# A change to a kernel

A Trainium2 kernel in Tile for eight cores. Each change is traced through the code before it is run; then its result is given, and at the end why.

## The reference

~~~python
import numpy as np
import jax
import jax.numpy as jnp
def _softmax(x, axis=-1):
    return jax.nn.softmax(x, axis=axis)
def _gelu(x):
    return jax.nn.gelu(x, approximate=True)
def _silu(x):
    return jax.nn.silu(x)
def _sigmoid(x):
    return jax.nn.sigmoid(x)
def _layernorm(x, axis=-1, eps=1e-05):
    m = jnp.mean(x, axis=axis, keepdims=True)
    v = jnp.var(x, axis=axis, keepdims=True)
    return (x - m) / jnp.sqrt(v + eps)
def _scatter_add(tgt, idx, src, axis=0):
    return tgt.at[idx].add(src)
def _segment_sum(src, seg, n):
    return jax.ops.segment_sum(src, seg, n)
kernel_name = 'mk_seq_postln_d1_jaxref_r8_eb6085'
def setup_float32(seed: int=0):
    np.random.seed(seed)
    _w = jnp.asarray
    def _L0_attn_setup():
        import jax, jax.numpy as jnp
        import numpy as np
        MAX_DIST = 8
        GUIDANCE_WEIGHT = 0.4
        EPS_MAG = 1e-06
        EPS_COS = 1e-08
        EPS_WSUM = 1e-08
        key = jax.random.key(0)
        k1, k2 = jax.random.split(key)
        embeddings = jax.random.normal(k1, (4, 256, 128), dtype=jnp.float32)
        guidance_trajectories = jax.random.normal(k2, (64, 128), dtype=jnp.float32)
        return {'embeddings': embeddings, 'guidance_trajectories': guidance_trajectories}
    _L0_attn_in = _L0_attn_setup()
    def _L0_ffn_setup():
        import jax, jax.numpy as jnp
        import numpy as np
        B, S, D, F, E = (4, 256, 128, 512, 8)
        LN_EPS = 1e-05
        key = jax.random.key(0)
        ks = jax.random.split(key, 6)
        sc = 0.02
        return {'x': jax.random.normal(ks[0], (B, S, D), dtype=jnp.float32), 'Wr': jax.random.normal(ks[1], (D, E), dtype=jnp.float32) * sc, 'br': jnp.zeros((E,), jnp.float32), 'ln_g': jnp.ones((D,), jnp.float32), 'ln_b': jnp.zeros((D,), jnp.float32), 'W1': jax.random.normal(ks[2], (E, D, F), dtype=jnp.float32) * sc, 'b1': jnp.zeros((E, F), jnp.float32), 'W2': jax.random.normal(ks[3], (E, F, D), dtype=jnp.float32) * sc, 'b2': jnp.zeros((E, D), jnp.float32)}
    _L0_ffn_in = _L0_ffn_setup()
    _d = {'L0_attn_embeddings': _L0_attn_in['embeddings'], 'L0_attn_guidance_trajectories': _L0_attn_in['guidance_trajectories'], 'L0_ffn_Wr': _L0_ffn_in['Wr'], 'L0_ffn_br': _L0_ffn_in['br'], 'L0_ffn_ln_g': _L0_ffn_in['ln_g'], 'L0_ffn_ln_b': _L0_ffn_in['ln_b'], 'L0_ffn_W1': _L0_ffn_in['W1'], 'L0_ffn_b1': _L0_ffn_in['b1'], 'L0_ffn_W2': _L0_ffn_in['W2'], 'L0_ffn_b2': _L0_ffn_in['b2']}
    _x0 = _d['L0_attn_embeddings']
    _d['L0_attn_embeddings'] = jax.random.normal(jax.random.fold_in(jax.random.key(0), 1), (16, 256, 128), dtype=_x0.dtype)
    del _x0
    return _d
def reference_float32(L0_attn_embeddings, L0_attn_guidance_trajectories, L0_ffn_Wr, L0_ffn_br, L0_ffn_ln_g, L0_ffn_ln_b, L0_ffn_W1, L0_ffn_b1, L0_ffn_W2, L0_ffn_b2):
    def _L0_attn_ref(embeddings, guidance_trajectories):
        import jax, jax.numpy as jnp
        import numpy as np
        MAX_DIST = 8
        GUIDANCE_WEIGHT = 0.4
        EPS_MAG = 1e-06
        EPS_COS = 1e-08
        EPS_WSUM = 1e-08
        B, S, D = embeddings.shape
        W = min(MAX_DIST, S - 1)
        diffs = embeddings[:, 1:, :] - embeddings[:, :-1, :]
        pos = jnp.arange(S)[:, None]
        k = jnp.arange(W)[None, :]
        idx = pos - W + k
        valid = (idx >= 0) & (pos >= 1)
        windows = diffs[:, jnp.clip(idx, 0, S - 2), :]
        w = jnp.minimum(pos, W)
        j = k - (W - w)
        lin = jnp.where(w > 1, 0.1 + 0.9 * j / jnp.maximum(w - 1, 1), 0.1)
        pos_weights = jnp.where(valid, lin, 0.0).astype(embeddings.dtype)
        mag = jnp.linalg.norm(windows, axis=-1, keepdims=True)
        is_valid_mag = mag > EPS_MAG
        normed = jnp.where(is_valid_mag, windows / jnp.where(is_valid_mag, mag, 1.0), 0.0)
        mag_weights = jnp.tanh(mag * 2.0)
        combined = pos_weights[None, :, :, None] * mag_weights
        g_norm = jnp.linalg.norm(guidance_trajectories, axis=-1)
        a_norm = jnp.linalg.norm(normed, axis=-1)
        dots = jnp.einsum('bswd,gd->bswg', normed, guidance_trajectories)
        sims = dots / (jnp.maximum(a_norm, EPS_COS)[..., None] * jnp.maximum(g_norm, EPS_COS))
        g_weights = jax.nn.softmax(sims * 2.0, axis=-1)
        influence = jnp.einsum('bswg,gd->bswd', g_weights, guidance_trajectories)
        blended = (1.0 - GUIDANCE_WEIGHT) * normed + GUIDANCE_WEIGHT * influence
        weight_sum = jnp.maximum(combined.sum(axis=2), EPS_WSUM)
        trajectories = (blended * combined).sum(axis=2) / weight_sum
        return trajectories
    def _L0_ffn_ref(x, Wr, br, ln_g, ln_b, W1, b1, W2, b2):
        import jax, jax.numpy as jnp
        import numpy as np
        B, S, D, F, E = (4, 256, 128, 512, 8)
        LN_EPS = 1e-05
        tokens_shape = x.shape[:-1]
        xt = x.reshape(-1, x.shape[-1])
        router_logits = xt @ Wr + br
        router_probs = jax.nn.softmax(router_logits, axis=-1)
        gates = jnp.max(router_probs, axis=-1, keepdims=True)
        idx = jnp.argmax(router_probs, axis=-1)
        onehot = jax.nn.one_hot(idx, E, dtype=xt.dtype)
        mu = jnp.mean(xt, axis=-1, keepdims=True)
        var = jnp.mean(jnp.square(xt - mu), axis=-1, keepdims=True)
        xn = (xt - mu) * jax.lax.rsqrt(var + LN_EPS) * ln_g + ln_b
        h = jnp.einsum('te,td,edf->tf', onehot, xn, W1) + b1[idx]
        h = jax.nn.relu(h)
        y = jnp.einsum('te,tf,efd->td', onehot, h, W2) + b2[idx]
        y = y * gates
        return y.reshape(tokens_shape + (y.shape[-1],))
    x = L0_attn_embeddings
    x = _layernorm(x + _L0_attn_ref(x, L0_attn_guidance_trajectories), axis=-1)
    x = _layernorm(x + _L0_ffn_ref(x, L0_ffn_Wr, L0_ffn_br, L0_ffn_ln_g, L0_ffn_ln_b, L0_ffn_W1, L0_ffn_b1, L0_ffn_W2, L0_ffn_b2), axis=-1)
    return x
_drawn_inputs = setup_float32
def setup_float32(seed=0):
    import zlib
    import numpy as np
    out = dict(_drawn_inputs(seed))
    spreads = {'L0_ffn_br': (0.0, 0.376),
     'L0_ffn_ln_g': (1.0, 0.6),
     'L0_ffn_ln_b': (0.0, 0.8),
     'L0_ffn_b1': (0.0, 0.8),
     'L0_ffn_b2': (0.0, 0.463)}
    factors = {'L0_ffn_Wr': 2.717, 'L0_ffn_W1': 4.831, 'L0_ffn_W2': 3.854}
    for name, (base, spread) in spreads.items():
        noise = np.random.default_rng([zlib.crc32(name.encode()), seed]).standard_normal(out[name].shape)
        drawn = base * np.exp(spread * noise) if base else spread * noise
        out[name] = jnp.asarray(drawn.astype(out[name].dtype))
    for name, factor in factors.items():
        out[name] = (out[name] * factor).astype(out[name].dtype)
    return out
def setup_inputs():
    return {k: jnp.asarray(v).astype(jnp.bfloat16) for k, v in setup_float32(0).items()}
def reference(**inputs):
    out = reference_float32(**{k: v.astype(jnp.float32) for k, v in inputs.items()})
    return jax.tree.map(lambda v: v.astype(jnp.bfloat16), out)
~~~

## The kernel

This version passes the check below.

~~~python
import numpy as np
import ml_dtypes
from concourse import mybir
import concourse.bass as bass
from concourse.libnrt import logical_to_physical_core_id, PhysicalAddress, get_dma_mask_from_physical
F32 = mybir.dt.float32
BF = mybir.dt.bfloat16
U32 = mybir.dt.uint32
ACT = mybir.ActivationFunctionType
ALU = mybir.AluOpType
AX = mybir.AxisListType
def input_shard_spec():
    ax = ("core_a", "core_b", "hbm")
    return {"L0_attn_embeddings": (ax, None, None), "L0_ffn_W1": (ax, None, None), "L0_ffn_b1": (ax, None)}
def _consts():
    bf = ml_dtypes.bfloat16
    at = np.zeros((256, 256), np.float32)
    rs = np.ones(256, np.float32)
    for s in range(1, 256):
        w = min(s, 8)
        rs[s] = 10.0 * (w - 1) if w > 1 else 10.0
        for k in range(w):
            at[s - w + k, s] = (w - 1) + 9 * k if w > 1 else 1.0
    a = at.reshape(128, 2, 128, 2).transpose(0, 1, 3, 2).reshape(128, 512).astype(bf)
    cf = (1e-8 * rs.reshape(128, 2)).astype(np.float32)
    cf = np.concatenate([cf, np.arange(128, dtype=np.float32)[:, None], np.zeros((128, 1), np.float32)], 1)
    return a, cf
ORDER = ((0, 3, 4, 5, 2, 1, 6, 7), (0, 3, 4, 1, 5, 2, 6, 7))
UNITS = (
    ((0, 0, "A"), (0, 1, "A"), (3, 0, "A"), (3, 1, "A"), (4, 0, "A"), (4, 1, "A"), (5, 0, "A"), (5, 1, "A"),
     (1, 0, "A"), (1, 1, "A"), (2, 0, "D"), (2, 1, "A"), (6, 0, "A"), (6, 1, "D"), (7, 0, "A"), (7, 1, "A")),
    ((0, 0, "E"), (3, 0, "A"), (0, 1, "E"), (3, 1, "A"), (4, 0, "A"), (4, 1, "A"), (1, 0, "D"), (1, 1, "A"),
     (5, 0, "A"), (5, 1, "D"), (2, 0, "A"), (2, 1, "D"), (6, 0, "A"), (6, 1, "A"), (7, 0, "D"), (7, 1, "A")),
)
HOW = (
    {0: "V", 3: "V", 4: "V", 5: "Q", 1: "V", 2: "Q", 6: "P", 7: "P"},
    {0: "E", 3: "V", 4: "Q", 1: "V", 5: "P", 2: "V", 6: "P", 7: "P"},
)
AHEAD = 3
def kernel(tc, ins, outs):
    nc = tc.nc
    x, g = ins["L0_attn_embeddings"], ins["L0_attn_guidance_trajectories"]
    out = outs[0]
    V, S, T, P = nc.vector, nc.scalar, nc.tensor, nc.gpsimd
    at_np, cf_np = _consts()
    at_d = nc.inline_tensor(at_np, name="at")
    cf_d = nc.inline_tensor(cf_np, name="cf")
    E = mybir.EngineType
    with (
        tc.sbuf_pool(name="k", bufs=1) as k,
        tc.sbuf_pool(name="w", bufs=2) as w,
        tc.sbuf_pool(name="hsp", bufs=6) as hsp,
        tc.sbuf_pool(name="xmp", bufs=16) as xmp,
        tc.psum_pool(name="pa", bufs=6) as pa,
        tc.psum_pool(name="py", bufs=1) as py,
    ):
        gsb = k.tile([64, 128], BF, name="gsb")
        nc.sync.dma_start(out=gsb[:], in_=g[:, :])
        xt = k.tile([128, 2, 2, 128], BF, name="xt")
        nc.sync.dma_start(out=xt[:], in_=x.rearrange("b (p j) d -> p b j d", j=2))
        warm = k.tile([128, 2], F32, name="warm")
        wr = k.tile([128, 8], BF, name="wr")
        nc.sync.dma_start(out=wr[:], in_=ins["L0_ffn_Wr"][:, :])
        lg = k.tile([128, 2], BF, name="lg")
        nc.sync.dma_start(out=lg[:, 0:1], in_=ins["L0_ffn_ln_g"].rearrange("(p o) -> p o", o=1))
        nc.sync.dma_start(out=lg[:, 1:2], in_=ins["L0_ffn_ln_b"].rearrange("(p o) -> p o", o=1))
        w1 = k.tile([128, 512], BF, name="w1")
        nc.sync.dma_start(out=w1[:], in_=ins["L0_ffn_W1"].rearrange("o d f -> d (o f)"))
        b1 = k.tile([1, 512], BF, name="b1")
        nc.sync.dma_start(out=b1[:], in_=ins["L0_ffn_b1"][:, :])
        atb = k.tile([128, 512], BF, name="atb")
        nc.sync.dma_start(out=atb[:], in_=at_d[:])
        cf = k.tile([128, 4], F32, name="cf_sb")
        nc.sync.dma_start(out=cf[:], in_=cf_d[:])
        brb = k.tile([128, 8], BF, name="brb")
        nc.sync.dma_start(out=brb[:], in_=ins["L0_ffn_br"].rearrange("(o e) -> o e", o=1).broadcast_to([128, 8]))
        b2 = k.tile([8, 128], BF, name="b2")
        nc.sync.dma_start(out=b2[:], in_=ins["L0_ffn_b2"][:, :])
        w2 = k.tile([128, 8, 4, 128], BF, name="w2")
        for q in range(2):
            nc.sync.dma_start(out=w2[:, 4 * q:4 * q + 4], in_=ins["L0_ffn_W2"][4 * q:4 * q + 4].rearrange("e (p c) d -> p e c d", c=4))
        at = atb[:].rearrange("p (a j q) -> p a j q", a=2, j=2)
        epsr, iotap = cf[:, 0:2], cf[:, 2:3]
        ones = k.tile([128, 128], BF, name="ones")
        ident_t = k.tile([128, 128], BF, name="ident")
        shift_t = k.tile([128, 128], BF, name="shift")
        nident_t = k.tile([128, 128], BF, name="nident")
        ident, shift, nident = ident_t[:], shift_t[:], nident_t[:]
        mh = k.tile([128, 8], F32, name="mh")
        xTs = k.tile([128, 2, 2, 132], BF, name="xTs")
        xn = k.tile([128, 2, 2, 128], BF, name="xn")
        every = k.tile([128, 2, 8, 256], BF, name="every")
        junk = k.tile([128, 1024], F32, name="junk")
        gss = k.tile([64, 2], F32, name="gss")
        gn = k.tile([64, 128], BF, name="gn")
        gw = k.tile([128, 2, 72], BF, name="gw")
        gT = k.tile([128, 64], BF, name="gT")
        g4 = k.tile([64, 137], BF, name="g4")
        cw = k.tile([128, 8], F32, name="cw")
        xws = k.tile([128, 2, 2, 8], F32, name="xws")
        brf = k.tile([128, 8], F32, name="brf")
        mm = k.tile([128, 128], BF, name="mm")
        lgf = k.tile([128, 2], F32, name="lgf")
        wp = k.tile([128, 8, 512], BF, name="wp")
        wmine = k.tile([128, 512], BF, name="wmine")
        nrow = k.tile([1, 128], BF, name="nrow")
        yb = [py.tile([128, 2, 128], F32, name=f"yb{h}") for h in range(2)]
        D = [dict() for _ in range(2)]
        def warmup(n, cols=128):
            wm = pa.tile([128, 512], F32, name="wm", tag="A")
            for _ in range(n):
                T.matmul(wm[:, 0:cols], lhsT=ones[:], rhs=(ones[:] if cols == 128 else atb[:, 0:cols]), start=True, stop=True, skip_group_check=True)
        def setup():
            V.memset(ones[:], 1.0)
            V.memset(warm[:], 0.0)
            S.activation(warm[:, 1:2], warm[:, 0:1], ACT.Exp)
            P.affine_select(ident, ones[:], pattern=[[-1, 128]], compare_op=ALU.is_equal, fill=0.0, base=0, channel_multiplier=1)
            P.affine_select(shift, ones[:], pattern=[[-1, 128]], compare_op=ALU.is_equal, fill=0.0, base=-1, channel_multiplier=1)
            P.memset(mh[:], -0.5)
            P.memset(every[:, 1, 1:6, :], 0.0)
            V.tensor_scalar(nident, ident, -1.0, None, ALU.mult)
            V.memset(xTs[:, :, 0, 128:132], 0.0)
            V.memset(xn[:, :, :, 0], 1.0)
            V.memset(g4[:, 128:129], 0.0)
            V.memset(nrow[:], -1.0)
        def gss_():
            V.scalar_tensor_tensor(junk[0:64, 0:128], gsb[:], 1.0, gsb[:], ALU.mult, ALU.mult, accum_out=gss[:, 0:1])
            V.tensor_scalar(gss[:, 0:1], gss[:, 0:1], 1e-16, None, ALU.max)
            P.tensor_tensor(gss[:, 1:2], gss[:, 0:1], mh[0:64, 0:1], ALU.pow)
            V.memset(every[:, 0, 1:6, :], 0.0)
            V.tensor_copy(gw[:, 0, 64:72], wr[:])
            V.tensor_scalar(gw[:, 1, 64:72], wr[:], -1.0, None, ALU.mult)
            V.tensor_scalar(g4[:, 0:128], gsb[:], 0.4, None, ALU.mult)
        def front_pe(h):
            d = D[h]
            d["pd"] = pd = pa.tile([128, 512], F32, name="pd", tag="A")
            d["dif"] = dif = pd[:, 0:256].rearrange("p (j d) -> p j d", j=2)
            T.matmul(dif, lhsT=nident, rhs=xt[:, h], start=True, stop=False, skip_group_check=True)
            for j in range(2):
                T.matmul(dif[:, j], lhsT=(shift if j else ident), rhs=xt[:, h, 1 - j, :], start=False, stop=True, skip_group_check=True)
            d["pt"] = pt = pa.tile([128, 1024], BF, name="pt", tag="A")
            for j in range(2):
                T.transpose(pt[:, 128 * j:128 * j + 128], xt[:, h, j, :], ident)
        def front_ss(h):
            d = D[h]
            dif = d["dif"]
            d["ss"] = ss = w.tile([128, 2], F32, name="ss")
            S.activation(junk[:, 256 * h:256 * h + 128], dif[:, 0], ACT.Square, accum_out=ss[:, 0:1])
            S.activation(junk[:, 256 * h + 128:256 * h + 256], dif[:, 1], ACT.Square, accum_out=ss[:, 1:2])
            V.tensor_copy(xTs[:, h, :, 0:128], d["pt"][:, 0:256].rearrange("p (j q) -> p j q", j=2))
        def front_iv(h):
            d = D[h]
            sc = w.tile([128, 2], F32, name="sc")
            V.tensor_scalar(sc[:], d["ss"][:], 1e-19, None, ALU.max)
            d["iv"] = iv = w.tile([128, 2], F32, name="iv")
            P.tensor_tensor(iv[:], sc[:], mh[:, 0:2], ALU.pow)
        def gprep_a():
            V.tensor_scalar(gn[:], gsb[:], gss[:, 1:2], 2.0, ALU.mult, ALU.mult)
            D[0]["ptg"] = ptg = pa.tile([128, 1024], BF, name="ptg", tag="A")
            T.transpose(ptg[:, 0:64], gn[:], ident[0:64, 0:64])
            T.transpose(ptg[:, 64:128], gsb[:], ident[0:64, 0:64])
        def gprep_b():
            ptg = D[0]["ptg"]
            V.tensor_copy(gw[:, 0, 0:64], ptg[:, 0:64])
            S.mul(gw[:, 1, 0:64], ptg[:, 0:64], -1.0)
            S.copy(gT[:], ptg[:, 64:128])
        def gprep3():
            D[0]["psg"] = psg = pa.tile([128, 512], F32, name="psg", tag="A")
            T.matmul(psg[0:64, 0:8], lhsT=gT[:], rhs=wr[:], start=True, stop=True, skip_group_check=True)
            T.matmul(psg[:, 16:24], lhsT=ones[:], rhs=wr[:], start=True, stop=True, skip_group_check=True)
            for b in range(2):
                for j in range(2):
                    T.matmul(psg[:, 32 + 16 * b + 8 * j:40 + 16 * b + 8 * j], lhsT=xTs[:, b, j, 0:128], rhs=wr[:], start=True, stop=True, skip_group_check=True)
        def gprep4():
            psg = D[0]["psg"]
            V.tensor_scalar(g4[:, 129:137], psg[0:64, 0:8], 0.4, None, ALU.mult)
            V.tensor_scalar(cw[:], psg[:, 16:24], -1.0, None, ALU.mult)
            V.tensor_copy(xws[:].rearrange("p b j e -> p (b j e)"), psg[:, 32:64])
        def mprep():
            V.tensor_scalar(mm[:], ident, lgf[:, 0:1], None, ALU.mult)
            V.tensor_scalar(mm[0:1, :], nrow[:], lgf[0:1, 0:1], None, ALU.mult)
            V.tensor_copy(mm[:, 0:1], lg[:, 1:2])
        def wprep_pe():
            D[0]["pw"] = pw = pa.tile([128, 512], F32, name="pw", tag="A")
            T.matmul(pw[:], lhsT=mm[:], rhs=w1[:], start=True, stop=False)
            T.matmul(pw[:], lhsT=ident[0:1, :], rhs=b1[:], start=False, stop=True)
        def wprep_evac():
            S.copy(wmine[:], D[0]["pw"][:])
        def gather():
            with tc.collective(replica_groups=[list(range(8))], shared_outs=[wp[:]], sems=1) as cc:
                (recv,) = cc.sems
                cc.remote_dma_broadcast_einops(wp[:], wmine[:], remote_sem=recv, repeat="R p f -> S p R f")
                cc.wait_inc(recv, 16, acquire=[wp[:]])
        def attn(h):
            d = D[h]
            dif, pd, ss, iv = d["dif"], d["pd"], d["ss"], d["iv"]
            dw = pd[:, 256:272].rearrange("p (j c) -> p j c", j=2)
            po = pa.tile([128, 512], F32, name="po", tag="A")
            dots = po[:, 0:128].rearrange("p (j c) -> p j c", j=2)
            for j in range(2):
                hi = xTs[:, h, 1, 0:128] if j == 0 else xTs[:, h, 0, 1:129]
                T.matmul(dots[:, j], lhsT=hi, rhs=gw[:, 0, 0:64], start=True, stop=False, skip_group_check=True)
                T.matmul(dots[:, j], lhsT=xTs[:, h, j, 0:128], rhs=gw[:, 1, 0:64], start=False, stop=True, skip_group_check=True)
            for j in range(2):
                hi = xTs[:, h, 1, 0:128] if j == 0 else xTs[:, h, 0, 1:129]
                T.matmul(dw[:, j], lhsT=hi, rhs=gw[:, 0, 64:72], start=True, stop=False, skip_group_check=True)
                T.matmul(dw[:, j], lhsT=xTs[:, h, j, 0:128], rhs=gw[:, 1, 64:72], start=False, stop=True, skip_group_check=True)
            yield
            inv = w.tile([128, 2], F32, name="inv")
            V.scalar_tensor_tensor(inv[:], ss[:], 1e-12, iv[:], ALU.is_gt, ALU.mult)
            mag = w.tile([128, 2], F32, name="mag")
            V.tensor_tensor(mag[:], ss[:], iv[:], ALU.mult)
            nm = w.tile([128, 2], F32, name="nm")
            V.tensor_reduce(nm[:], dots, AX.X, ALU.max, negate=True)
            bi = w.tile([128, 2], F32, name="bi")
            V.tensor_tensor(bi[:], nm[:], inv[:], ALU.mult)
            c = w.tile([128, 2], F32, name="c")
            S.activation(c[:], mag[:], ACT.Tanh, scale=2.0)
            ex = w.tile([128, 2, 64], F32, name="ex")
            den = w.tile([128, 2], F32, name="den")
            for j in range(2):
                S.activation(ex[:, j], dots[:, j], ACT.Exp, bias=bi[:, j:j + 1], scale=inv[:, j:j + 1], accum_out=den[:, j:j + 1])
            yield
            cs = w.tile([128, 2], F32, name="cs")
            V.scalar_tensor_tensor(cs[:], c[:], 0.6, inv[:], ALU.mult, ALU.mult)
            cn = [w.tile([128, 137], BF, name=f"cn{j}") for j in range(2)]
            V.tensor_scalar(cn[0][:, 0:128], dif[:, 0], cs[:, 0:1], None, ALU.mult)
            S.mul(cn[1][:, 0:128], dif[:, 1], cs[:, 1:2])
            for j in range(2):
                P.tensor_copy(cn[j][:, 128:129], c[:, j:j + 1])
            yield
            rd = w.tile([128, 2], F32, name="rd")
            V.reciprocal(rd[:], den[:])
            Q = w.tile([128, 2, 64], BF, name="Q")
            for j in range(2):
                V.tensor_scalar(Q[:, j], ex[:, j], rd[:, j:j + 1], c[:, j:j + 1], ALU.mult, ALU.mult)
            if h:
                yield
            for j in range(2):
                V.tensor_scalar(cn[j][:, 129:137], dw[:, j], cs[:, j:j + 1], None, ALU.mult)
            yield
            ws = po[:, 128:130]
            for j in range(2):
                for a in range(2):
                    T.matmul(ws[:, j:j + 1], lhsT=at[:, a, j], rhs=cn[a][:, 128:129], start=(a == 0), stop=(a == 1), skip_group_check=True)
            paq = pa.tile([128, 512], F32, name="paq", tag="A")
            for a in range(2):
                T.matmul(paq[0:64, 0:256], lhsT=Q[:, a], rhs=at[:, a].rearrange("p j q -> p (j q)"), start=(a == 0), stop=(a == 1))
            aq = w.tile([64, 2, 128], BF, name="aq")
            S.copy(aq[:], paq[0:64, 0:256].rearrange("p (j q) -> p j q", j=2))
            rw = w.tile([128, 2], F32, name="rw")
            V.tensor_tensor(rw[:], ws, epsr, ALU.max)
            V.reciprocal(rw[:], rw[:])
            if h:
                yield
            pn = pa.tile([128, 512], F32, name="pn", tag="A")
            num = pn[:, 0:274].rearrange("p (j c) -> p j c", j=2)
            first = True
            for j in range(2):
                for a in range(2):
                    T.matmul(num[:, j], lhsT=at[:, a, j], rhs=cn[a][:], start=first, stop=False, skip_group_check=True)
                    first = False
            yield
            for j in range(2):
                T.matmul(num[:, j], lhsT=aq[:, j], rhs=g4[:], start=False, stop=True, skip_group_check=True)
            yield
            z = w.tile([128, 2, 128], F32, name="z")
            zw = w.tile([128, 2, 8], F32, name="zw")
            st = w.tile([128, 2, 6], F32, name="st")
            mv = w.tile([128, 2, 2], F32, name="mv")
            for j in range(2):
                V.scalar_tensor_tensor(z[:, j], num[:, j, 0:128], rw[:, j:j + 1], xt[:, h, j, :], ALU.mult, ALU.add)
            yield
            for j in range(2):
                V.bn_stats(st[:, j], z[:, j])
            for j in range(2):
                V.bn_aggr(mv[:, j], st[:, j])
            vv = w.tile([128, 2, 2], F32, name="vv")
            V.tensor_scalar(vv[:, 0], mv[:, :, 1], 1e-5, None, ALU.add)
            V.tensor_scalar(vv[:, 1], mv[:, :, 1], 1.0 + 1e-5, 1e-10, ALU.mult, ALU.add)
            rr = w.tile([128, 2, 2], F32, name="rr")
            P.tensor_tensor(rr[:, 0], vv[:, 0], mh[:, 0:2], ALU.pow)
            P.tensor_tensor(rr[:, 1], vv[:, 1], mh[:, 0:2], ALU.pow)
            for j in range(2):
                V.scalar_tensor_tensor(zw[:, j], num[:, j, 129:137], rw[:, j:j + 1], xws[:, h, j], ALU.mult, ALU.add)
            for j in range(2):
                V.scalar_tensor_tensor(zw[:, j], cw[:], mv[:, j, 0:1], zw[:, j], ALU.mult, ALU.add)
            yield
            lo = w.tile([128, 2, 8], F32, name="lo")
            for j in range(2):
                V.scalar_tensor_tensor(lo[:, j], zw[:, j], rr[:, 0, j:j + 1], brf[:], ALU.mult, ALU.add)
            m8 = w.tile([128, 2, 8], F32, name="m8")
            x8 = w.tile([128, 2, 8], U32, name="x8")
            for j in range(2):
                V.max(m8[:, j], lo[:, j])
            nb = w.tile([128, 1], F32, name="nb")
            xi = w.tile([128, 2], BF, name="xi")
            for j in range(2):
                V.max_index(x8[:, j], m8[:, j], lo[:, j])
            V.scalar_tensor_tensor(nb[:], mv[:, 0, 0:1], -1.0, rr[:, 1, 0:1], ALU.mult, ALU.mult)
            V.tensor_copy(xi[:], x8[:, :, 0])
            S.activation(xn[:, h, 0, 1:128], z[:, 0, 1:128], ACT.Identity, scale=rr[:, 1, 0:1], bias=nb[:])
            V.tensor_scalar(xn[:, h, 1, 1:128], z[:, 1, 1:128], mv[:, 1, 0:1], rr[:, 1, 1:2], ALU.subtract, ALU.mult)
            yield
            pmi = pa.tile([128, 512], F32, name="pmi", tag="A")
            for j in range(2):
                T.matmul(pmi[:, 128 * j:128 * j + 128], lhsT=xi[:, j:j + 1].broadcast_to([128, 128]), rhs=ident, start=True, stop=True, skip_group_check=True)
            pxn = pa.tile([128, 1024], BF, name="pxn", tag="A")
            for j in range(2):
                T.transpose(pxn[:, 128 * j:128 * j + 128], xn[:, h, j], ident)
            d["mis"] = mis = w.tile([128, 256], BF, name="mis")
            S.copy(mis[:], pmi[:, 0:256])
            d["xnT"] = xnT = w.tile([128, 256], BF, name="xnT")
            V.tensor_copy(xnT[:], pxn[:, 0:256])
            d["msk"] = msk = {}
            for e in ORDER[h]:
                m = xmp.tile([128, 256], BF, name="m")
                msk[e] = m
                how = HOW[h][e]
                if how == "V":
                    V.scalar_tensor_tensor(m[:], mis[:], float(e), xnT[:], ALU.is_equal, ALU.mult)
                else:
                    (P if how == "Q" else V).tensor_scalar(m[:], mis[:], float(e), None, ALU.is_equal)
                    if how != "E":
                        P.tensor_tensor(m[:], m[:], xnT[:], ALU.mult)
                if e != ORDER[h][0]:
                    yield
            d["x1"] = x1 = w.tile([128, 2, 128], F32, name="x1")
            for j in range(2):
                P.tensor_scalar(x1[:, j], z[:, j], mv[:, j, 0:1], rr[:, 0, j:j + 1], ALU.subtract, ALU.mult)
            d["ohT"] = ohT = w.tile([8, 256], BF, name="ohT")
            V.tensor_scalar(ohT[:], mis[0:8, :], iotap[0:8], None, ALU.is_equal)
            yield
            ngm = w.tile([128, 2], F32, name="ngm")
            V.tensor_scalar(ngm[:], m8[:, :, 0], -1.0, None, ALU.mult)
            el = w.tile([128, 2, 8], F32, name="el")
            gd = w.tile([128, 2], F32, name="gd")
            for j in range(2):
                S.activation(el[:, j], lo[:, j], ACT.Exp, bias=ngm[:, j:j + 1], accum_out=gd[:, j:j + 1])
            d["gate"] = gate = w.tile([128, 2], F32, name="gate")
            V.reciprocal(gate[:], gd[:])
            yield
        def ffn(h):
            d = D[h]
            xnT, msk = d["xnT"], d["msk"]
            y = yb[h]
            hs = {}
            def second(i):
                e, u, _ = UNITS[h][i]
                last = i == len(UNITS[h]) - 1
                for j in range(2):
                    for c2 in range(2):
                        T.matmul(y[:, j], lhsT=hs[i][:, c2, 128 * j:128 * j + 128], rhs=w2[:, e, 2 * u + c2, :], start=(i == 0 and j == 0 and c2 == 0), stop=(last and c2 == 1), skip_group_check=True)
            for i, (e, u, how) in enumerate(UNITS[h]):
                m = msk[e]
                src = xnT if how == "E" else m
                hp = pa.tile([128, 2, 256], F32, name="hp", tag="A")
                for c2 in range(2):
                    T.matmul(hp[:, c2], lhsT=wp[:, e, 2 * u + c2::4], rhs=src[:], start=True, stop=True, skip_group_check=True)
                hs[i] = hsp.tile([128, 2, 256], BF, name="hs")
                if how == "E":
                    V.scalar_tensor_tensor(hs[i][:], hp[:], 0.0, m[:].rearrange("p (o t) -> p o t", o=1).broadcast_to([128, 2, 256]), ALU.max, ALU.mult)
                elif how == "D":
                    V.tensor_scalar(hs[i][:], hp[:], 0.0, None, ALU.max)
                else:
                    S.activation(hs[i][:], hp[:], ACT.Relu)
                if i == len(UNITS[h]) - 3:
                    for j in range(2):
                        T.matmul(y[:, j], lhsT=d["ohT"][:, 128 * j:128 * j + 128], rhs=b2[:], start=False, stop=False, skip_group_check=True)
                if i >= AHEAD:
                    second(i - AHEAD)
                yield
            for i in range(len(UNITS[h]) - AHEAD, len(UNITS[h])):
                second(i)
                yield
        def tail(h):
            d = D[h]
            y = yb[h]
            x2 = w.tile([128, 2, 128], F32, name="x2")
            st2 = w.tile([128, 2, 6], F32, name="st2")
            mv2 = w.tile([128, 2, 2], F32, name="mv2")
            for j in range(2):
                V.scalar_tensor_tensor(x2[:, j], y[:, j], d["gate"][:, j:j + 1], d["x1"][:, j], ALU.mult, ALU.add)
            for j in range(2):
                V.bn_stats(st2[:, j], x2[:, j])
            for j in range(2):
                V.bn_aggr(mv2[:, j], st2[:, j])
            v3 = w.tile([128, 2], F32, name="v3")
            V.tensor_scalar(v3[:], mv2[:, :, 1], 1e-5, None, ALU.add)
            r3 = w.tile([128, 2], F32, name="r3")
            P.tensor_tensor(r3[:], v3[:], mh[:, 0:2], ALU.pow)
            yield
            nb3 = w.tile([128, 2], F32, name="nb3")
            V.scalar_tensor_tensor(nb3[:], mv2[:, :, 0], -1.0, r3[:], ALU.mult, ALU.mult)
            V.tensor_scalar(every[:, h, 0, 0:128], x2[:, 0], mv2[:, 0, 0:1], r3[:, 0:1], ALU.subtract, ALU.mult)
            S.activation(every[:, h, 0, 128:256], x2[:, 1], ACT.Identity, scale=r3[:, 1:2], bias=nb3[:, 1:2])
            yield
        ov = out.rearrange("(r b) (p j) d -> p b r (j d)", r=8, j=2)
        def send(h):
            with tc.collective(replica_groups=[list(range(8))], shared_outs=[every[:, h]], sems=1, alternate_barrier_sems=not h) as cc:
                recv = cc.sems[0]
                for arm in tc.SwitchCoreId([mybir.EngineType.Pool], n=128):
                    lgc = arm.logical
                    r = lgc % 8
                    tgt = logical_to_physical_core_id(lgc - r, 0, trn_type="TRN2")
                    pa_ = PhysicalAddress.from_phys(tgt)
                    if r:
                        mask = get_dma_mask_from_physical(arm.pa.phys, tgt)
                        cc.remote_dma(every[:, h, r, :], every[:, h, 0, :], remote_sem=recv, pid=pa_.pnc, routing_id=pa_.rid, dma_engine_mask=mask)
                    else:
                        cc.wait_entry_barrier(synchronizes=[every[:, h]])
                        cc.wait_inc(recv, 16 * 3 + 8 * 4, acquire=[every[:, h]])
            nc.sync.dma_start(out=ov[:, h], in_=every[:, h])
        allc = {E.PE, E.Pool, E.DVE, E.Activation}
        gens = {"a": attn(0), "b": attn(1), "f": ffn(0), "F": ffn(1), "t": tail(0)}
        def emit(seq):
            for t in seq.split():
                if t in gens:
                    next(gens[t], None)
                elif t[0] == "w":
                    warmup(int(t[1:]), 512)
                elif t[0] == "*":
                    for _ in gens[t[1]]:
                        pass
        with tc.manual_schedule(engines=allc):
            setup()
            warmup(20)
            gss_()
            front_pe(0)
            gprep_a()
            front_pe(1)
            V.tensor_copy(lgf[:], lg[:])
            front_ss(0)
            front_iv(0)
            gprep_b()
            mprep()
            front_ss(1)
            front_iv(1)
            gens["a"], gens["b"] = attn(0), attn(1)
            emit("a b")
            gprep3()
            wprep_pe()
            emit("a a")
            wprep_evac()
            emit("a")
            gprep4()
            emit("a b")
            P.tensor_copy(brf[:], brb[:])
            P.memset(every[:, :, 6:, :], 0.0)
            gather()
            emit("a b a w9 a a b a b b f f b b a a a f b f b f f f a a a a f f b f f f b f f b f b f b a F f b F f b F f b F t F F F t b F F b *F")
            emit("*t")
        send(0)
        with tc.manual_schedule(engines=allc):
            for _ in tail(1):
                pass
        send(1)
~~~

## The check

Each version is built for the chip and then run in the instruction-level simulator with its race detector on. The run must end, and the outputs must be finite and agree with the reference within bounds. A version can fail by a data race, a semaphore race, a deadlock, NaN or inf, wrong values, a read of memory that it has not written, or a refusal by the build. The simulator fills memory that was never written with NaN and refuses most reads of bytes that still belong to an earlier tile. Tile gives a tile its slot at its first write; tiles of one tag take their slots in the order in which the code first writes them, while other ready work may be reordered; a deadlock over slots is found when the kernel is built. The race detector takes semaphore waits and drains, with what follows from them, as order. Queue order serves between TensorE's matmuls and transposes, except in the row-tile case below; on another engine it does not order a compute instruction's write after an earlier compute instruction's read, whatever the distance. It also counts as data races, when nothing orders them, two engines on one PSUM bank and 32-partition quadrant, reads included; two matmuls from different row tiles of one tiling mode into one bank and quadrant; and two Pool instructions in which different Q7 cores both read or both write the same 16 partitions, the cores being counted from each operand's start partition. A wait on an engine's compute instruction covers its earlier compute instructions. Most reads of SBUF or PSUM bytes last written under another tensor's name are refused, padding included.

## Change 1, to the kernel above

~~~diff
--- before.py
+++ after.py
@@ -312,10 +312,14 @@
             S.copy(mis[:], pmi[:, 0:256])
             d["xnT"] = xnT = w.tile([128, 256], BF, name="xnT")
             V.tensor_copy(xnT[:], pxn[:, 0:256])
+            d["z"], d["mv"], d["rr"], d["lo"], d["m8"] = z, mv, rr, lo, m8
+            yield
+        def masks(h):
+            d = D[h]
+            mis, xnT = d["mis"], d["xnT"]
             d["msk"] = msk = {}
             for e in ORDER[h]:
-                m = xmp.tile([128, 256], BF, name="m")
-                msk[e] = m
+                msk[e] = m = xmp.tile([128, 256], BF, name="m")
                 how = HOW[h][e]
                 if how == "V":
                     V.scalar_tensor_tensor(m[:], mis[:], float(e), xnT[:], ALU.is_equal, ALU.mult)
@@ -323,22 +327,26 @@
                     (P if how == "Q" else V).tensor_scalar(m[:], mis[:], float(e), None, ALU.is_equal)
                     if how != "E":
                         P.tensor_tensor(m[:], m[:], xnT[:], ALU.mult)
-                if e != ORDER[h][0]:
-                    yield
-            d["x1"] = x1 = w.tile([128, 2, 128], F32, name="x1")
-            for j in range(2):
-                P.tensor_scalar(x1[:, j], z[:, j], mv[:, j, 0:1], rr[:, 0, j:j + 1], ALU.subtract, ALU.mult)
-            d["ohT"] = ohT = w.tile([8, 256], BF, name="ohT")
-            V.tensor_scalar(ohT[:], mis[0:8, :], iotap[0:8], None, ALU.is_equal)
-            yield
+                yield
+        def gate(h):
+            d = D[h]
+            lo, m8, z, mv, rr = d["lo"], d["m8"], d["z"], d["mv"], d["rr"]
             ngm = w.tile([128, 2], F32, name="ngm")
             V.tensor_scalar(ngm[:], m8[:, :, 0], -1.0, None, ALU.mult)
             el = w.tile([128, 2, 8], F32, name="el")
             gd = w.tile([128, 2], F32, name="gd")
             for j in range(2):
                 S.activation(el[:, j], lo[:, j], ACT.Exp, bias=ngm[:, j:j + 1], accum_out=gd[:, j:j + 1])
-            d["gate"] = gate = w.tile([128, 2], F32, name="gate")
-            V.reciprocal(gate[:], gd[:])
+            yield
+            rg = w.tile([128, 2], F32, name="rg")
+            V.tensor_tensor(rg[:], rr[:, 0], gd[:], ALU.mult)
+            d["eg"] = eg = w.tile([128, 2], F32, name="eg")
+            V.scalar_tensor_tensor(eg[:], gd[:], 1e-5, gd[:], ALU.mult, ALU.mult)
+            d["ohT"] = ohT = w.tile([8, 256], BF, name="ohT")
+            V.tensor_scalar(ohT[:], d["mis"][0:8, :], iotap[0:8], None, ALU.is_equal)
+            d["x1"] = x1 = w.tile([128, 2, 128], BF, name="x1")
+            for j in range(2):
+                P.tensor_scalar(x1[:, j], z[:, j], mv[:, j, 0:1], rg[:, j:j + 1], ALU.subtract, ALU.mult)
             yield
         def ffn(h):
             d = D[h]
@@ -364,36 +372,33 @@
                     V.tensor_scalar(hs[i][:], hp[:], 0.0, None, ALU.max)
                 else:
                     S.activation(hs[i][:], hp[:], ACT.Relu)
-                if i == len(UNITS[h]) - 3:
-                    for j in range(2):
-                        T.matmul(y[:, j], lhsT=d["ohT"][:, 128 * j:128 * j + 128], rhs=b2[:], start=False, stop=False, skip_group_check=True)
                 if i >= AHEAD:
                     second(i - AHEAD)
                 yield
+            for j in range(2):
+                T.matmul(y[:, j], lhsT=d["ohT"][:, 128 * j:128 * j + 128], rhs=b2[:], start=False, stop=False, skip_group_check=True)
+                T.matmul(y[:, j], lhsT=ident, rhs=d["x1"][:, j], start=False, stop=False, skip_group_check=True)
             for i in range(len(UNITS[h]) - AHEAD, len(UNITS[h])):
                 second(i)
                 yield
         def tail(h):
             d = D[h]
             y = yb[h]
-            x2 = w.tile([128, 2, 128], F32, name="x2")
             st2 = w.tile([128, 2, 6], F32, name="st2")
             mv2 = w.tile([128, 2, 2], F32, name="mv2")
             for j in range(2):
-                V.scalar_tensor_tensor(x2[:, j], y[:, j], d["gate"][:, j:j + 1], d["x1"][:, j], ALU.mult, ALU.add)
-            for j in range(2):
-                V.bn_stats(st2[:, j], x2[:, j])
+                V.bn_stats(st2[:, j], y[:, j])
             for j in range(2):
                 V.bn_aggr(mv2[:, j], st2[:, j])
             v3 = w.tile([128, 2], F32, name="v3")
-            V.tensor_scalar(v3[:], mv2[:, :, 1], 1e-5, None, ALU.add)
+            V.tensor_tensor(v3[:], mv2[:, :, 1], d["eg"][:], ALU.add)
             r3 = w.tile([128, 2], F32, name="r3")
             P.tensor_tensor(r3[:], v3[:], mh[:, 0:2], ALU.pow)
             yield
             nb3 = w.tile([128, 2], F32, name="nb3")
             V.scalar_tensor_tensor(nb3[:], mv2[:, :, 0], -1.0, r3[:], ALU.mult, ALU.mult)
-            V.tensor_scalar(every[:, h, 0, 0:128], x2[:, 0], mv2[:, 0, 0:1], r3[:, 0:1], ALU.subtract, ALU.mult)
-            S.activation(every[:, h, 0, 128:256], x2[:, 1], ACT.Identity, scale=r3[:, 1:2], bias=nb3[:, 1:2])
+            V.tensor_scalar(every[:, h, 0, 0:128], y[:, 0], mv2[:, 0, 0:1], r3[:, 0:1], ALU.subtract, ALU.mult)
+            S.activation(every[:, h, 0, 128:256], y[:, 1], ACT.Identity, scale=r3[:, 1:2], bias=nb3[:, 1:2])
             yield
         ov = out.rearrange("(r b) (p j) d -> p b r (j d)", r=8, j=2)
         def send(h):
@@ -412,7 +417,7 @@
                         cc.wait_inc(recv, 16 * 3 + 8 * 4, acquire=[every[:, h]])
             nc.sync.dma_start(out=ov[:, h], in_=every[:, h])
         allc = {E.PE, E.Pool, E.DVE, E.Activation}
-        gens = {"a": attn(0), "b": attn(1), "f": ffn(0), "F": ffn(1), "t": tail(0)}
+        gens = {"a": attn(0), "b": attn(1), "f": ffn(0), "F": ffn(1), "t": tail(0), "m": masks(0), "M": masks(1), "g": gate(0), "G": gate(1)}
         def emit(seq):
             for t in seq.split():
                 if t in gens:
@@ -448,7 +453,7 @@
             P.tensor_copy(brf[:], brb[:])
             P.memset(every[:, :, 6:, :], 0.0)
             gather()
-            emit("a b a w9 a a b a b b f f b b a a a f b f b f f f a a a a f f b f f f b f f b f b f b a F f b F f b F f b F t F F F t b F F b *F")
+            emit("a b a w9 a a b a b m m b g f f b b m m m f b f b f f f m m m g f f b f f f b f M M f M f M F f M F f M F f f M t F F G F M *f F F t F F F G *F")
             emit("*t")
         send(0)
         with tc.manual_schedule(engines=allc):
~~~

### Trace

1. Hunks in order.
 - `attn` ends after `V.tensor_copy(xnT[:], ...)`. It stores `z, mv, rr, lo, m8` in `d` and yields.
 - New generator `masks(h)` writes the `m` tiles (pool `xmp`, 16 slots) and yields after every expert.
 - New generator `gate(h)` makes `ngm, el, gd`, then `rg`, `eg`, `ohT` and `x1`. `x1` is now BF and is scaled by `rg`; tag `gate` is gone.
 - In `ffn`, the `ohT`/`b2` matmuls move behind the unit loop, and an `ident` by `x1` matmul into `y` joins them.
 - In `tail`, `x2` is removed. `bn_stats`, the DVE normalise and the ACT normalise read `y` (PSUM `yb0`/`yb1`), and `eg` replaces 1e-5.
 - `gens` gains m, M, g, G, and the long `emit` string is new.

2. Do the tokens reach each generator in a legal order? `attn(0)` now has 10 yields, and `attn(1)` has 12 because of its two `if h: yield`. Before the long string, a has taken 5 steps and b 2. The string starts `a b a w9 a a b a b`: a6, b3, a7, a8, a9, b4, a10, b5. The first `m` thus comes after a10, which binds `mis`, `xnT`, `z`, `lo` and `m8`. Continuing: m1 m2 b6 g1 f1 f2 b7 b8 m3 m4 m5 f3 b9 f4 b10 f5 f6 f7 m6 m7 m8 g2 f8 f9 b11 f10 f11 f12 b12 f13 M1. So M1 follows b12, and both `attn` bodies have run in full.

3. Is each mask bound when `ffn` asks for `msk[e]`? For h=0 the order is 0,3,4,5,2,1,6,7. f1 needs e0 (m1), f3 needs e3 (m2), f5 e4 (m3), f7 e5 (m4), f9 e1 (m6), f11 e2 (m5), f13 e6 (m7), f15 e7 (m8). All eight m steps precede f8, and the first four come before their users. For h=1 the tail is f13 M1 M2 f14 M3 f15 M4 F1 f16 M5 F2 f17 M6 F3 f18 f19 M7 t1 F4 F5 G1 F6 M8 *f F7 F8 and so on, with t2 and G2 before *F. F1 needs e0 (M1), F2 e3 (M2), F5 e4 (M3), F7 e1 (M4), F9 e5 (M5), F11 e2 (M6), F13 e6 (M7), F15 e7 (M8). Every lookup finds its tile.

4. Are `x1`, `ohT` and `eg` written before use? f17 is the first step past the 16 units; it reads `d["ohT"]` and `d["x1"]`, bound by g2 before f8. F17 lies in `*F`, after G2. `tail(0)` begins at t1, after f19, whose `second(15)` is the last write of `yb0`. `tail(1)` follows the whole first block. Both columns of `x1`, `eg`, `rg` and `gd` are filled by loops over j or by full-width instructions, so no unwritten byte is read.

5. PSUM accumulation in `y`. The only start is `start=(i == 0 and j == 0 and c2 == 0)` in `second(0)`. It clears the whole bank's written-bits, so the first j=1 matmul overwrites and the rest add. The new matmuls come between `second(12)` and `second(13)`, with `start=False`, on columns whose bits are already set, so they add. The later stop in `second(15)` clears nothing. `lhsT=ident` and `x1[:, j]` are both BF with K=128, M=128, N=128, and the result is tokens by d, the layout of `y[:, j]`. The `ohT` matmul has K=8 from partition 0, the same row start as the K=128 ones, so no second row tile appears in the bank.

6. Does the algebra hold? Before: LN(x1 + y/gd). Multiplied by gd it is LN(gd·x1 + y), with eps becoming gd²·1e-5. The code has `rg` = rr0·gd, `x1` = (z−mean)·rg, and `eg` = (gd·1e-5)·gd. `v3` = var + eg, and both normalising writes use the mean and `r3` of `y`. The signs match: `nb3` = −mean·r3 for ACT, subtract then multiply for DVE. `rr[:, 0]` is the [128,2] rstd of var+1e-5, the same quantity the old `x1` used.

7. Does BF `x1` cost too much? Rounding is at most about 2^-8 relative on the residual. gd lies between 1 and 8 and divides out again in the normalisation. That is of the size of the final bf16 rounding in `every`. The matmul by an identity adds exact products into fp32. The tolerance is not printed, but the error is comparable to those already present in the bf16 masks and hidden values.

8. Two engines on the `y` bank. `V.tensor_scalar(every[...], y[:, 0], ...)` and `S.activation(every[...], y[:, 1], ...)` read one bank on all quadrants, and nothing in the arithmetic links them. The Trainium skill's PSUM page says read against read by two engines collides, and disjoint columns do not help. Does something order them? Tile tracks overlap by bank within a tensor and serialises any same-bank pair of two engines; `yb0` is one tile, so the ACT read gets a wait on the DVE read. PE's last write against `bn_stats` is a true dependency on the same tile and gets one as well.

9. Operand legality. `bn_stats` and the normalise each take a single PSUM tensor input; the scalars `mv2` and `r3` are F32 [128,1] in SBUF. Pool's `tensor_scalar` reads `z`, `mv`, `rg` and writes `x1`, all SBUF starting at partition 0, so its cores keep their own partitions. Both pointer scalars there are F32. `eg` takes `gd` twice, both SBUF at partition 0.

10. Slots. Each `w` tag is allocated once per h against two slots, `rg` and `eg` included; `m` uses 16 of 16. For `hs` (6 slots), the peak is in the overlap: after f15 units 12, 13, 14 live; F1 makes 4; f16 writes a fifth before `second(12)` frees one; F2 makes 5; f17 frees one; F3 makes 5; f18 and f19 leave 3. The peak of 5 stays under 6. On tag `A`, `pd1`, `po1` and `pn0` live together at the start of the long string with one short-lived `wm`. `pn0` dies at a8 before `pmi0`/`pxn0`; `pd1` dies at b5 and `po1` at b6, while `pn1` spans b7 to b10 beside single `hp` tiles. In the long string at most about five of six are held, and each release is issued before the next claim that needs it. PSUM stays at 6+2 banks. SBUF shrinks with `x2` gone and `x1` halved.

11. Collectives. `gather` and `send` keep their place and text; Pool's mask work still follows `gather()` in emission, `wp` is covered by `acquire`, and `tail(0)` completes through `*t` before `send(0)`. The new Pool write in g2 touches neither `wp` nor `every`.

12. Weighing. No missing producer, stale slot, or cyclic claim turned up, and the rescaled normalisation is equivalent. The riskiest new access is ACT and DVE both reading `y` in `tail`, closed by the per-bank serialisation on the single tile `yb[h]`. The rounding of `x1` is a smaller residual doubt. The version should pass.

Verdict before the run: it passes the check (chance of passing: 86 in 100).

### Result

The version passed the check.

## Why change 1 passed

A near version gave wrong values:

~~~text
AssertionError: relative error 2.524813e-02 > 2e-2
assert 0.025248132155922563 < 0.02
~~~

From that version to this one:

~~~diff
--- before.py
+++ after.py
@@ -454,5 +454,5 @@
             P.memset(every[:, :, 6:, :], 0.0)
             gather()
-            emit("a b a w9 a a b a b m m b g f f b b m m m f b f b f f f m m m g f f b f f f b f M M f M f M F f M F f M F f M t F F G F M *f F F t F F F G *F")
+            emit("a b a w9 a a b a b m m b g f f b b m m m f b f b f f f m m m g f f b f f f b f M M f M f M F f M F f M F f f M t F F G F M *f F F t F F F G *F")
             emit("*t")
         send(0)
~~~

The easiest place to break was the meeting of `ffn(0)` and `tail(0)` on `yb[0]`. In the changed code, `tail` takes its statistics directly from PSUM with `V.bn_stats(st2[:, j], y[:, j])`, so every matmul into `y` must be emitted before the first `t`.

`ffn(0)` yields 19 times: 16 units, then `second(13)`, `second(14)` and `second(15)`. The passing string has `F f f M t`: those two `f` are the 18th and 19th, so `t` follows `second(15)`.

The near string has one `f` fewer before `t`, so `second(15)` is left to the later `*f`. `bn_stats` then sees `y` without unit `(7, 1, "A")`, while the normalising writes at the second `t` follow `*f` and read the complete sum. Mean and `r3` are therefore off only for tokens routed to expert 7. That accounts for a finite, small miss, `0.025248132155922563 < 0.02`; the message names no instruction.

Dependencies follow emission order, so a matmul emitted after a read is ordered after it as a write after a read. No race is reported.

The other risk, DVE and ACT both reading `y`, is closed by Tile serialising two engines on one bank of a tile.

On a chip. No chip run of this version is shown, and a pass in the simulator leaves that open.

The trace in hindsight. Step 4 decided it, placing `t1` "after f19, whose `second(15)` is the last write of `yb0`". The recount agrees: 19 `f` tokens stand before the first `t`, and `*f` then has nothing left to emit. Steps 2, 3 and the `hs` peak of 5 in step 10 also recount correctly. Step 7 left the tolerance open; the message prints 2e-2, and the pass settles that BF `x1` fits within it on these inputs. The weighing named the shared bank reads as riskiest and did not name the order of step 4, though the near run failed on exactly that order. The "about five of six" total for tag `A` in step 10 is an estimate for the long string; the successful build shows that the slots suffice.

To carry over. When a hand-written emission string interleaves generators and a consumer now reads a PSUM accumulator directly, count the producer's yields up to the consumer's first token. In this kernel, where the matmuls into `y` carry `skip_group_check=True`, a matmul emitted later is ordered after the read, so no race is reported and only the compared values show it.
